# A change to a kernel

A Trainium2 kernel in raw Bass. Each change is traced through the code before it is run; then its result is given, and at the end why.

## The inputs

From the reference program:

~~~python
kernel_name = 'mk_recurrent_d2_jaxref_r8_8e7c6c'
~~~

The reference program's inputs, by name, type and shape:

~~~text
L0_attn_x: float32 [1, 2048, 128]
L0_attn_Wq: float32 [128, 128]
L0_attn_bq: float32 [128]
L0_attn_Wk: float32 [128, 128]
L0_attn_bk: float32 [128]
L0_attn_Wv: float32 [128, 128]
L0_attn_bv: float32 [128]
L0_ffn_Wqkv: float32 [384, 128]
L0_ffn_bqkv: float32 [384]
L0_ffn_Wo: float32 [128, 128]
L0_ffn_bo: float32 [128]
L0_ffn_g1: float32 [128]
L0_ffn_be1: float32 [128]
L0_ffn_g2: float32 [128]
L0_ffn_be2: float32 [128]
L0_ffn_Wg: float32 [8, 128]
L0_ffn_W1: float32 [8, 128, 512]
L0_ffn_b1: float32 [8, 512]
L0_ffn_W2: float32 [8, 512, 128]
L0_ffn_b2: float32 [8, 128]
L1_attn_W_qkv: float32 [128, 384]
L1_attn_W_out: float32 [128, 128]
L1_ffn_g1: float32 [128]
L1_ffn_g2: float32 [128]
L1_ffn_Wq: float32 [128, 128]
L1_ffn_Wkc: float32 [32, 128]
L1_ffn_Wvc: float32 [32, 128]
L1_ffn_Wo: float32 [128, 128]
L1_ffn_Wr: float32 [8, 128]
L1_ffn_expert_bias: float32 [8]
L1_ffn_sW1: float32 [128, 128]
L1_ffn_sW2: float32 [128, 128]
L1_ffn_sW3: float32 [128, 128]
L1_ffn_eW1: float32 [8, 128, 128]
L1_ffn_eW2: float32 [8, 128, 128]
L1_ffn_eW3: float32 [8, 128, 128]
~~~

## The kernel

This version passes the check below. Parts that the changes do not touch are left out, as marked.

~~~python
from contextlib import ExitStack
import concourse.bass as bass
from concourse import mybir
P = 128
T = 2048
NT = T // P
D = 128
F32 = mybir.dt.float32
F32R = mybir.dt.float32r
BF16 = mybir.dt.bfloat16
I32 = mybir.dt.int32
U32 = mybir.dt.uint32
# ... lines 13 to 16 left out
F0 = 512
FC0 = F0 // P
GROUP = 4
WINDOWS = -(-(NT + E0 - 1) // GROUP) * GROUP
GROUPS = WINDOWS // GROUP
# ... lines 22 to 66 left out
    def take(self, *shape):
        words = 1
        for d in shape:
            words *= d
        assert self.at + words <= self.size, (self.at, words, self.size)
        a = self.tensor[:, self.at:self.at + words]
        self.at += words
        names = "abcd"[:len(shape)]
        if len(shape) == 1:
            return a
        return a.rearrange(f"p ({' '.join(names)}) -> p {' '.join(names)}", **dict(zip(names, shape)))
class Link:
    def __init__(self, engine, sem):
        self.engine, self.sem, self.n = engine, sem, 0
# ... lines 81 to 94 left out
def over_tiles(engine, tile, ahead):
    tile(0, 0, first=True, more=ahead < NT)
    tile(1, 1)
    with engine.Fori(1, NT // 2 - 1) as j:
        for parity in range(2):
            tile(j * 2 + parity, parity)
    tile(NT - 2, 0, more=ahead < 2)
    tile(NT - 1, 1, more=False)
# ... lines 103 to 121 left out
def bass_recurrent_two_layers(nc, A, out):
    with ExitStack() as ctx:
        def sb(name, shape, dt=F32):
            return ctx.enter_context(nc.sbuf_tensor(name, shape, dt))
        def sem(name):
            return ctx.enter_context(nc.semaphore(name))
        ps = ctx.enter_context(nc.psum_tensor("ps", [P, 8, 512], F32))
# ... lines 129 to 131 left out
        region = Region(sb("region", [P, REGION]), REGION)
# ... lines 133 to 146 left out
        b1_col = sb("b1_col", [P, E0, FC0])
        w1 = region.take(E0, F0)
        w2 = region.take(E0, FC0, D)
        b2_row = region.take(E0, D)
        ident = sb("ident", [P, P])
        ones = sb("ones", [P, P])
        before = sb("before", [P, P])
        causal = sb("causal", [P, P])
        zeros = sb("zeros", [P, D])
        amask = sb("amask", [P, CS])
        mask4 = sb("mask4", [P, HG])
        ident_b = sb("ident_b", [P, P], BF16)
        amask_b = sb("amask_b", [P, CS], BF16)
        head_blocks = sb("head_blocks", [P, D])
        pair_ones = sb("pair_ones", [P, VZ])
        stats = sb("stats", [P, NT, 6])
        mv = sb("mv", [P, NT, 2])
        vare = sb("vare", [P, NT])
        mhalf = sb("mhalf", [P, NT])
        rstd = sb("rstd", [P, NT])
        lg = sb("lg", [P, NT, E0])
        best = sb("best", [P, NT])
        down_e = sb("down_e", [P, NT, E0])
        onehot = sb("onehot", [P, E0, NT])
        rank = sb("rank", [P, E0, NT])
        upto = sb("upto", [P, E0, NT])
        scanmask = sb("scanmask", [P, E0, NT])
        cnt_i = sb("cnt_i", [P, E0], I32)
        pad = sb("pad", [P, E0])
        end = sb("end", [P, E0])
        base = sb("base", [P, E0])
        slot_f = sb("slot_f", [P, NT])
        slot = sb("slot", [P, NT], U32)
        wstart = sb("wstart", [P, WINDOWS, E0])
        wcmp = sb("wcmp", [P, WINDOWS, E0])
        wexp_f = sb("wexp_f", [P, WINDOWS])
        wexp = sb("wexp", [P, WINDOWS], I32)
        xg = region.take(GROUP, D)
        overlay = region.at
        prob = region.take(2, T)
        probT = region.take(2, 512)
        rmax = sb("rmax", [P, NT])
        nmax = sb("nmax", [P, NT])
        rsum = sb("rsum", [P, NT])
# ... lines 191 to 197 stand in the diff
        yT = xn[:, :, :].rearrange("p t d -> p (t d)")
        wl1 = sb("wl1", [P, 3 * D + D + (D + 2 * DM) + D + E1])
        wq1, wk1, wv1, wout1, wmq, wmo, wr = (wl1[:, a:b] for a, b in cuts([D, D, D, D, D + 2 * DM, D, E1]))
        e13 = sb("e13", [P, ES, 2 * D])
        e2 = sb("e2", [P, ES, D])
        rg1_col = sb("rg1_col", [P, 1])
        rows1 = sb("rows1", [P, D + E1])
        rg2_row, eb_row = (rows1[:, a:b] for a, b in cuts([D, E1]))
        msq = sb("msq", [P, NT])
        rstdq = sb("rstdq", [P, NT])
        shift = sb("shift", [P, NT])
        each_group = [slice(TG * g, TG * (g + 1)) for g in range(NG)]
        region.reset()
        sm = region.take(2, H1, CS)
        p1T = region.take(H1 // 2, P)
        q1T = region.take(T)
        qk = region.take(2, 512)
        region.reset(8192)
        vz = region.take(2, 4 * GC, VZ)
        k4 = region.take(2, GC, HG, CS)
        xsum = region.take(NC)
        xcum = region.take(NC)
        cums = region.take(2, NC)
        mx1 = region.take(2, H1)
        rden = region.take(2 * P)
        kraw = region.take(512)
        region.reset(16384)
        qkv = region.take(NT, D + 2 * DM)
        ka = region.take(NT, M_ROWS)
        crossT = region.take(T)
        qtile2 = region.take(2, HM, M_ROWS)
        o1T = y[:, :, :].rearrange("p t d -> p (t d)")
        region.reset()
        om = region.take(NT, D)
        sp = region.take(SUM_RING, HM * P)
        mxp = region.take(HM, MU // HM)
        negm = region.take(HM)
        oT = region.take(HM * P)
        ol = region.take(HM, DM)
        rsm = region.take(HM)
        region.reset(6144)
        pm = region.take(HELD, 2 * HM * P)
        qmr = sb("qmr", [P, 4, HM * P], F32R)
        qm, qr = qmr[:, 0:2, :], qmr[:, 2:4, :]
        kr = sb("kr", [P, T], F32R)
        ehl = sb("ehl", [P, 2 * ES, 2 * D], F32R)
        xh, xl = kr, qmr
        eh = [ehl[:, e, :] for e in range(ES)]
        el = [ehl[:, ES + e, :] for e in range(ES)]
        region.reset(NT * D)
        lg1 = region.take(NT, E1)
        rw = region.take(NT, E1)
        top1 = region.take(NT, 8)
        topi1 = region.take(NT, 8).bitcast(U32)
        mrow = region.take(NT)
        w12 = region.take(2, NT)
        ix12 = region.take(2, NT)
        iota1 = region.take(NT, E1)
        comb = region.take(NT, ES)
        ctmp = region.take(NT, E1)
        sg = region.take(2, CH)
        h1T = region.take(2, CH)
        s_x = [sem(f"s_x{g}") for g in range(NG)]
        s_w0 = sem("s_w0"); s_rows0 = sem("s_rows0"); s_wexp = sem("s_wexp")
        s_const = sem("s_const"); s_zero = sem("s_zero"); s_zeroed = sem("s_zeroed")
        dve_step = sem("dve_step"); pool_step = sem("pool_step"); act_step = sem("act_step")
        var_ready = [sem(f"var{n}_ready") for n in range(5)]
        rstd_ready = [sem(f"rstd{n}_ready") for n in range(5)]
        xn_ready = sem("xn_ready")
        d_filled = sem("d_filled"); d_drained = sem("d_drained")
        a_filled = sem("a_filled"); a_drained = sem("a_drained")
        y0_ready = sem("y0_ready"); yn_ready = sem("yn_ready")
        y_ready = sem("y_ready"); onehot_ready = sem("onehot_ready")
# ... lines 271 to 277 stand in the diff
        s_w1 = sem("s_w1")
        zn_ready = sem("zn_ready"); z_ready = sem("z_ready"); g_ready = sem("g_ready"); x1_ready = sem("x1_ready")
        xsum_ready = sem("xsum_ready"); mask_ready = sem("mask_ready"); zeros_ready = sem("zeros_ready")
        k0_filled = sem("k0_filled"); k4_ready = sem("k4_ready"); f_filled = sem("f_filled"); f_drained = sem("f_drained")
        s_done = sem("s_done"); half_done = sem("half_done"); s_read = sem("s_read"); mx1_ready = sem("mx1_ready")
        p_ready = sem("p_ready"); p_turned = sem("p_turned"); pT_ready = sem("pT_ready"); pv_done = sem("pv_done")
        rden_ready = sem("rden_ready"); n_ready = sem("n_ready"); high_ready = sem("high_ready"); ka_ready = sem("ka_ready")
        qk_ready = sem("qk_ready"); cv_ready = sem("cv_ready"); o1_ready = sem("o1_ready")
        nx_ready = sem("nx_ready"); wmq_ready = sem("wmq_ready"); rstdq_ready = sem("rstdq_ready"); q_high_ready = sem("q_high_ready"); q_low_ready = sem("q_low_ready")
        mx_filled = sem("mx_filled"); mx_read = sem("mx_read"); m_turned = sem("m_turned")
        tile_ready = sem("tile_ready"); q_turned = sem("q_turned"); qm_ready = sem("qm_ready")
        sum_step = sem("sum_step"); sum_ready = sem("sum_ready"); last_sum_ready = sem("last_sum_ready"); oT_ready = sem("oT_ready"); o_turned = sem("o_turned")
        mr_ready = sem("mr_ready"); st_filled = sem("st_filled"); p_whole = sem("p_whole"); round_done = sem("round_done")
        om_read = sem("om_read"); m_step = sem("m_step")
        eh_ready = sem("eh_ready"); el_ready = sem("el_ready"); xh_ready = sem("xh_ready"); xl_ready = sem("xl_ready")
        rx_ready = sem("rx_ready"); rexp_ready = sem("rexp_ready");
        h13_filled = sem("h13_filled"); sg_ready = sem("sg_ready"); h1T_ready = sem("h1T_ready"); e_filled = sem("e_filled")
        e_read = sem("e_read"); acc_ready = sem("acc_ready"); g1_ready = sem("g1_ready"); prod_ready = sem("prod_ready")
        def window_experts(engine, i):
            _, e = nc.values_load_multi_w_load_instructions(
                wexp[0:1, bass.ds(i * GROUP, GROUP)], engines=(engine,), min_val=0, max_val=E0 - 1,
                skip_runtime_bounds_check_because="wexp is a count of experts, and taken to at most E0 - 1")
            return e
        small = NT // 2
        scores_of = lambda i: ps[:, 4 + (2 * (i % 2) if i < small else 0):8, :].rearrange("p b c -> p (b c)")[:, 0:(i + 1) * P]
        prob_flat = prob.rearrange("p a b -> p (a b)")
        prob_of = lambda i: prob_flat[:, i % 4 * (T // 2):][:, 0:(i + 1) * P] if i < small else prob[:, i % 2, 0:(i + 1) * P]
        def bank(n):
            return ps[:, n, :]
        small = NT // 2
        early_order = [("mha", 0), ("mha", 1), ("mha", 2), ("norm", 0), ("mha", 3), ("project", 0), ("norm", 1), ("norm", 2), ("norm", 3)]
        early_order += [("turn_y", g) for g in range(NG)]
        early_order += [("scores", 0), ("scores", 1), ("logits", 0), ("values", 0), ("scores", 2), ("values", 1), ("ranks", 0)]
        for i in range(2, EARLY):
            if i + 1 < EARLY:
                early_order.append(("scores", i + 1))
            early_order.append(("values", i))
        after = {EARLY + 1: [("added", 0), ("added", 1)],
                 EARLY + 2: [("added", 2), ("added", 3), ("scaled", 0), ("scaled", 1)],
                 EARLY + 3: [("inputs", 0), ("inputs", 1), ("scaled", 2), ("scaled", 3)],
                 EARLY + 4: [("inputs", 2), ("inputs", 3), ("gate", 0), ("gate", 1), ("gate", 2), ("gate", 3)],
                 EARLY + 5: [("gated", 0), ("gated", 1), ("gated", 2), ("xn1", 0), ("xn1", 1), ("xn1", 2)],
                 EARLY + 6: [("gated", 3), ("xn1", 3)]}
        late_order = [("scores", EARLY)]
# ... lines 322 to 342 left out
        for i in range(NT + 2):
            more = beside.get(i, [])
            if i < NT:
                chunk_order.append(("chunk_scores", i))
            chunk_order += more[0:1]
# ... lines 348 to 353 left out
            chunk_order += more[1:2]
# ... lines 355 to 360 left out
            chunk_order += more[2:]
# ... lines 362 to 376 left out
        def _(sp):
# ... lines 378 to 386 left out
            sp.dma_start(w1[:, :, :], A["w1"]).then_inc(s_wexp, 16)
            sp.dma_start(b1_col[:, :, :], A["b1"]).then_inc(s_wexp, 16)
            sp.dma_start(w2[:, :, :, :], A["w2"]).then_inc(s_wexp, 16)
            sp.dma_start(b2_row[:, :, :], A["b2"].partition_broadcast(P)).then_inc(s_wexp, 16)
# ... lines 391 to 398 left out
            sp.dma_start(xg[:, :, :], rin[:, 0:GROUP, :]).then_inc(xg_loaded, 16)
            with sp.Fori(1, GROUPS) as i:
                sp.wait_ge(xg_turned, i)
                sp.dma_start(xg[:, :, :], rin[:, bass.ds(i * GROUP, GROUP), :]).then_inc(xg_loaded, 16)
                sp.wait_ge(og_ready, i * GROUP)
                sp.dma_start(rout[:, bass.ds((i - 1) * GROUP, GROUP), :], og[:, :, :]).then_inc(og_stored, 16)
            sp.wait_ge(og_ready, GROUPS * GROUP)
            sp.dma_start(rout[:, (GROUPS - 1) * GROUP:GROUPS * GROUP, :], og[:, :, :]).then_inc(og_stored, 16)
            sp.wait_ge(og_stored, 16 * GROUPS)
# ... lines 408 to 414 left out
        def _(pool):
            link = Link(pool, pool_step)
            pool.memset(zeros[:, :], 0.0).then_inc(s_zero, 1)
            link.mark(pool.memset(ident[:, :], 0.0))
# ... lines 419 to 422 left out
            link.mark(pool.affine_select(out=ident[:, :], in_=ident[:, :], compare_op=ALU.not_equal, fill=1.0,
# ... lines 424 to 435 left out
            def inverse_deviation(n, g, eps):
                r = each_group[g]
                pool.wait_ge(var_ready[n], TG * (g + 1))
                link(pool.tensor_scalar(vare[:, r], mv[:, r, 1], eps, None, ALU.add))
# ... lines 440 to 445 left out
            def inverse_root(n, g, eps):
# ... lines 447 to 449 left out
                link(pool.tensor_tensor(msq[:, r], msq[:, r], mv[:, r, 1], ALU.add))
                link(pool.tensor_scalar(vare[:, r], msq[:, r], eps, None, ALU.add))
# ... lines 452 to 455 left out
            for g, r in enumerate(each_group):
                pool.wait_ge(xn_ready, TG * (g + 1))
                pool.tensor_tensor(y[:, r, :], xn[:, r, :], rows(bo_row, TG), ALU.add).then_inc(y0_ready, 1)
# ... lines 459 to 468 left out
            link.mark(pool.tensor_copy(ident_b[:, :], ident[:, :]))
# ... lines 470 to 493 left out
            pool.wait_ge(og_stored, 16 * GROUPS)
# ... lines 495 to 508 left out
            link(pool.tensor_scalar(msq[:, :], msq[:, :], 1e-6, None, ALU.add))
# ... lines 510 to 540 left out
            def cross_added(g):
                pool.wait_ge(cv_ready, g + 1)
                pool.wait_ge(n_ready, 2 * g + 2)
                pool.tensor_tensor(o1T[:, tokens(g)], o1T[:, tokens(g)], crossT[:, tokens(g)], ALU.add).then_inc(o1_ready, 1)
# ... lines 545 to 548 left out
            def whole_sum(i, p, first):
# ... lines 550 to 555 left out
                ins = pool.tensor_tensor(o, held(tiles[0]), held(tiles[1]), ALU.add)
                if len(tiles) == 3:
# ... lines 558 to 560 left out
                    ins = pool.tensor_tensor(o, o, held(tiles[2]), ALU.add)
                ins.then_inc(sum_ready, 1)
            cross_added(NG - 1)
            def shared_tile(i, parity, first=False, more=True):
# ... lines 565 to 574 left out
        def _(dve):
# ... lines 576 to 606 left out
            def residual(g):
# ... lines 608 to 610 left out
                dve.tensor_tensor(y[:, each_group[g], :], bank(k % 2).rearrange("p (t d) -> p t d", t=TG),
                                  y[:, each_group[g], :], ALU.add).then_inc(d_drained, 1)
                dve.wait_ge(d_drained, k + 1)
                variances(1, g, y)
            def norm(g):
# ... lines 616 to 618 left out
                dve.tensor_tensor(y[:, r, :], y[:, r, :], rows(be1_row, TG), ALU.add).then_inc(y_ready, TG)
# ... lines 620 to 631 left out
            def places(_):
# ... lines 633 to 636 left out
                fl = lambda a: a[:, :, :].rearrange("p e t -> p (e t)")
                link(dve.tensor_tensor_scan(fl(upto), fl(scanmask), bank(k % 2)[:, NT * E0:2 * NT * E0], 0.0, ALU.mult, ALU.add))
                link(dve.tensor_tensor(rank[:, :, :], upto[:, :, :], of_tile, ALU.subtract))
                link(dve.tensor_tensor(rank[:, :, :], rank[:, :, :], in_tile, ALU.add))
                dve.sem_inc(d_drained, 1)
                link(dve.tensor_scalar(cnt_i[:, :], upto[:, :, NT - 1], float(P - 1), None, ALU.add))
                sh = P.bit_length() - 1
                link(dve.tensor_scalar(cnt_i[:, :], cnt_i[:, :], sh, sh, ALU.logical_shift_right, ALU.logical_shift_left))
                link(dve.tensor_copy(pad[:, :], cnt_i[:, :]))
                link(dve.tensor_tensor_scan(end[:, :], ones[:, 0:E0], pad[:, :], 0.0, ALU.mult, ALU.add))
                link(dve.tensor_tensor(base[:, :], end[:, :], pad[:, :], ALU.subtract))
                link(dve.tensor_tensor(rank[:, :, :], rank[:, :, :], base[:, :].unsqueeze(2).broadcast_to([P, E0, NT]), ALU.add))
                link(dve.tensor_tensor(rank[:, :, :], rank[:, :, :], onehot[:, :, :], ALU.mult))
                link(dve.tensor_reduce(slot_f[:, :], rank[:, :, :].rearrange("p e t -> p t e"), AX.X, ALU.add))
                dve.tensor_copy(slot[:, :], slot_f[:, :]).then_inc(slot_ready, 1)
                link(dve.tensor_tensor(wcmp[:, :, :], end[:, :].unsqueeze(1).broadcast_to([P, WINDOWS, E0]), wstart[:, :, :], ALU.is_le))
                link(dve.tensor_reduce(wexp_f[:, :], wcmp[:, :, :], AX.X, ALU.add))
                dve.tensor_scalar(wexp[:, :], wexp_f[:, :], float(E0 - 1), None, ALU.min).then_inc(wexp_ready, 1)
            def row_max(i):
                dve.wait_ge(score_done, i + 1)
                s = scores_of(i)
                diag = s[:, P * i:P * (i + 1)]
                link(dve.tensor_tensor(diag, diag, causal[:, :], ALU.add))
                link(dve.tensor_reduce(rmax[:, i:i + 1], s, AX.X, ALU.max))
                dve.tensor_scalar(nmax[:, i:i + 1], rmax[:, i:i + 1], -float(D) ** -0.5, None, ALU.mult).then_inc(nmax_ready, 1)
            def attention_out(i):
                k = attention_fill["values", i]
                dve.wait_ge(prob_ready, i + 1)
                link(dve.reciprocal(rinv[:, i:i + 1], rsum[:, i:i + 1]))
                dve.wait_ge(d_filled, k + 1)
                dve.scalar_tensor_tensor(out=s0[:, i, :], in0=bank(k % 2)[:, 0:D], scalar=rinv[:, i:i + 1], in1=bv_row,
                                         op0=ALU.mult, op1=ALU.add).then_inc(d_drained, 1)
            turned_y = lambda g: drain(attention_fill["turn_y", g], yT[:, 512 * g:512 * (g + 1)])
            steps = dict(scores=row_max, values=attention_out, mha=residual, norm=norm, turn_y=turned_y, logits=router, ranks=places)
            for stage, i in early_order:
                if stage in steps:
                    steps[stage](i)
            dve.wait_ge(s_wexp, 64)
            dve.wait_ge(wexp_ready, 1)
            def rows_turned(i):
                dve.wait_ge(xg_turned, i + 1)
                if not isinstance(i, int) or i > 0:
                    dve.wait_ge(h_done, i * GROUP)
# ... lines 680 to 698 stand in the diff
                mix(i)
            mix(GROUPS - 1, more=False)
            def experts_added(g):
                r = each_group[g]
                dve.wait_ge(gathered[g], 16 * TG)
                link(dve.tensor_tensor(moe[:, r, :], y[:, r, :], moe[:, r, :], ALU.add))
                variances(2, g, moe)
            def gate_inputs(g):
                r = each_group[g]
                dve.wait_ge(zn_ready, TG * (g + 1))
                link(dve.tensor_tensor(moe[:, r, :], moe[:, r, :], rows(g2_row, TG), ALU.mult))
                dve.tensor_tensor(moe[:, r, :], moe[:, r, :], rows(be2_row, TG), ALU.add).then_inc(z_ready, 1)
            def gated(g):
                r = each_group[g]
                dve.wait_ge(g_ready, g + 1)
                dve.wait_ge(d_drained, attention_fill["values", TG * g + TG - 1] + 1)
                link(dve.tensor_tensor(moe[:, r, :], moe[:, r, :], s0[:, r, :], ALU.mult))
                dve.tensor_tensor(x[:, r, :], x[:, r, :], moe[:, r, :], ALU.add).then_inc(x1_ready, 1)
                dve.wait_ge(x1_ready, g + 1)
                variances(3, g, x)
            steps = dict(scores=row_max, values=attention_out, added=experts_added, inputs=gate_inputs, gated=gated)
            for stage, i in late_order:
                if stage in steps:
                    steps[stage](i)
            def drain1(stage, g, dst, src):
                dve.wait_ge(f_filled, fill_of[stage, g] + 1)
                return dve.tensor_copy(dst, src)
            def turned1(g):
                drain1("turn1", g, xnT[:, tokens(g)], bank(1)).then_inc(f_drained, 1)
            def queries1(g):
                drain1("q1", g, q1T[:, tokens(g)], bank(1)).then_inc(f_drained, 1)
            def values1(g):
                if g >= 2:
                    dve.wait_ge(pv_done, TG * (g - 1))
                else:
                    dve.wait_ge(zeros_ready, 1)
                drain1("v1", g, vz[CS:P, g % 2, :, :].rearrange("p n (x h d) -> p n x h d", x=3, h=2)[:, :, 0:3:2, 1, :],
                       bank(1)[CS:P, :].rearrange("p (n e d) -> p n e d", e=2, d=D1)).then_inc(f_drained, 1)
            def high_keys(g):
                r = each_group[g]
                dve.wait_ge(f_drained, drained_by["qkv", 2 * g + 1])
                dve.tensor_copy(ka[:, r, 0:DM].bitcast(F32R), qkv[:, r, D:D + DM]).then_inc(high_ready, 1)
            def keys_turned(g):
                drain1("kaT", g, kr[0:M_ROWS, tokens(g)], bank(1)[0:M_ROWS, :]).then_inc(f_drained, 1)
            def chunk_sums(_):
                dve.wait_ge(f_drained, drained_by["turn1", 3])
                link(dve.tensor_reduce(xsum[:, :], xnT[:, :].rearrange("p (c s) -> p c s", s=CS), AX.X, ALU.add))
                link(dve.tensor_scalar(xsum[:, :], xsum[:, :], 1.0 / CS, None, ALU.mult))
                link(dve.tensor_tensor_scan(xcum[:, :], ones[:, 0:NC], xsum[:, :], 0.0, ALU.mult, ALU.add))
# ... lines 748 to 753 left out
            def cross_weighted(g):
                dve.wait_ge(f_drained, drained_by["cross", g])
                c_ = crossT[:, tokens(g)].rearrange("p (c s) -> p c s", s=CS)
                dve.scalar_tensor_tensor(out=c_, in0=c_, scalar=1.0,
                                         in1=cums[:, 1, GC * g:GC * (g + 1)].unsqueeze(2).broadcast_to([P, GC, CS]),
                                         op0=ALU.add, op1=ALU.mult).then_inc(cv_ready, 1)
# ... lines 760 to 793 left out
            def last_sum(i):
                dve.wait_ge(round_done, i * NR + NR - SUM_RING)
                dve.wait_ge(p_whole, i * PAIRS + PAIRS)
                dve.tensor_tensor(sp[:, (NR - 1) % SUM_RING, :], pm[:, (PAIRS - 1) % HELD, 0:HM * P],
                                  pm[:, (PAIRS - 1) % HELD, HM * P:2 * HM * P], ALU.add).then_inc(last_sum_ready, 1)
            OSTEPS = 3
            def shared_out(i):
# ... lines 801 to 804 left out
                dve.tensor_reduce(ol[:, :, :], parts, AX.X, ALU.add).then_inc(om_read, 1)
# ... lines 806 to 821 left out
            def shared_tile(i, parity, first=False, more=True):
# ... lines 823 to 841 left out
            for g in range(NG + 1):
                if g < NG:
# ... lines 844 to 846 left out
                    dve.tensor_tensor(xn[:, r, :], bank(k % 2).rearrange("p (t d) -> p t d", t=TG), xn[:, r, :],
                                      ALU.add).then_inc(d_drained, 1)
# ... lines 849 to 859 left out
            dve.tensor_tensor(lg1[:, :, :], bank(k % 2)[:, 0:NT * E1].rearrange("p (t e) -> p t e", t=NT),
                              eb_row.unsqueeze(1).broadcast_to([P, NT, E1]), ALU.add).then_inc(d_drained, 1)
# ... lines 862 to 866 left out
            link(dve.tensor_reduce(mrow[:, :], rw[:, :, :], AX.X, ALU.add))
# ... lines 868 to 882 left out
            link(dve.tensor_scalar(w12[:, 0, :], w12[:, 1, :], 1.0, None, ALU.add))
# ... lines 884 to 889 left out
            link(dve.tensor_tensor(comb[:, :, 0:E1], comb[:, :, 0:E1], ctmp[:, :, :], ALU.add))
# ... lines 891 to 896 left out
            def add_expert(j, e):
# ... lines 898 to 900 left out
                for t in range(q_):
# ... lines 902 to 905 left out
                    dve.scalar_tensor_tensor(out=a_, in0=bank(4 + e % 2)[:, t * P:(t + 1) * P], scalar=c_, in1=a_,
                                             op0=ALU.mult, op1=ALU.add).then_inc(e_read, 1)
            def finish(j):
# ... lines 909 to 912 left out
                dve.tensor_tensor(y[:, some, :], y[:, some, :], x[:, some, :], ALU.add).then_inc(fin_ready, 1)
# ... lines 914 to 924 left out
            with dve.Fori(1, NCH) as j:
# ... lines 926 to 928 left out
        def _(act):
# ... lines 930 to 932 left out
            def projected(n):
                for g in range(4):
                    k = A_FILLS["proj"] + 4 * n + g
                    act.wait_ge(a_filled, k + 1)
                    if n < 3:
                        act.activation(dst[n][:, 512 * g:512 * (g + 1)], bank(2 + k % 2), ACT.Identity,
                                       bias=cols0[:, n:n + 1], scale=1.0).then_inc(a_drained, 1)
                    else:
                        act.activation(v[:, 4 * g:4 * g + 4, :].rearrange("p t d -> p (t d)"), bank(2 + k % 2),
                                       ACT.Copy).then_inc(a_drained, 1)
            def normalise(n, g, src, dst, ready):
                act.wait_ge(rstd_ready[n], g + 1)
                for t in range(TG * g, TG * (g + 1)):
                    act.activation(dst[:, t, :], src[:, t, :], ACT.Identity, bias=shift[:, t:t + 1],
                                   scale=rstd[:, t:t + 1]).then_inc(ready, 1)
            projected(0)
            projected(1)
            normalise(1, 0, y, y, yn_ready)
            normalise(1, 1, y, y, yn_ready)
            projected(2)
            normalise(1, 2, y, y, yn_ready)
            normalise(1, 3, y, y, yn_ready)
            projected(3)
            def exponents(i):
                act.wait_ge(nmax_ready, i + 1)
                if i >= small:
                    act.wait_ge(d_filled, attention_fill["values", i - 2] + 1)
                elif i >= 4:
                    act.wait_ge(d_filled, attention_fill["values", i - 4] + 1)
                act.activation(prob_of(i), scores_of(i), ACT.Exp, bias=nmax[:, i:i + 1], scale=float(D) ** -0.5,
                               accum_out=rsum[:, i:i + 1]).then_inc(prob_ready, 1)
            turn = [A_FILLS["turn"]]
            def turned(i, blocks):
                for b in blocks:
                    k = turn[0]
                    n = min(4, i + 1 - b) * P
                    act.wait_ge(a_filled, k + 1)
                    act.activation(probT[:, k % 2, 0:n], bank(2 + k % 2)[:, 0:n], ACT.Copy).then_inc(a_drained, 1)
                    turn[0] += 1
            waiting = []
            def score(i):
                waiting.append(i)
                if i < 2 or i == EARLY:
                    exponents(waiting.pop())
            def value(i):
                blocks = range(0, i + 1, 4)
                turned(i, blocks[:2])
                while waiting:
                    exponents(waiting.pop(0))
                turned(i, blocks[2:])
            steps = dict(scores=score, values=value)
# ... lines 984 to 994 stand in the diff
                act.activation(moe[:, r, :], moe[:, r, :], ACT.Silu).then_inc(g_ready, 1)
            steps = dict(scores=score, values=value, gate=gate,
                         scaled=lambda g: normalise(2, g, moe, moe, zn_ready),
                         xn1=lambda g: normalise(3, g, x, xn, xn_ready))
            for stage, i in late_order:
                if stage in steps:
                    steps[stage](i)
            def keys1(g):
                if g == 0:
                    act.wait_ge(mask_ready, 1)
                    act.wait_ge(k0_filled, 1)
                    for h in range(HG):
                        ins = act.activation(k4[:, 0, :, h, :], bank(2).rearrange("p (c s) -> p c s", s=CS), ACT.Copy,
                                             scale=mask4[:, h:h + 1])
                    ins.then_inc(k4_ready, 1)
                    return
                act.wait_ge(f_filled, fill_of["k1", g] + 1)
                if g >= 2:
                    act.wait_ge(k4_ready, g)
                act.activation(kraw[:, :], bank(1), ACT.Copy).then_inc(f_drained, 1)
            def values1(g):
                act.wait_ge(f_filled, fill_of["v1", g] + 1)
                if g >= 2:
                    act.wait_ge(pv_done, TG * (g - 1))
                else:
                    act.wait_ge(zeros_ready, 1)
                act.activation(vz[0:CS, g % 2, :, :].rearrange("p n (x h d) -> p n x h d", x=3, h=2)[:, :, 0:3:2, 0, :],
                               bank(1)[0:CS, :].rearrange("p (n e d) -> p n e d", e=2, d=D1), ACT.Copy).then_inc(f_drained, 1)
            def projected1(u):
                W3 = D + 2 * DM
                act.wait_ge(rstdq_ready, 1)
                act.wait_ge(f_filled, fill_of["qkv", u] + 1)
                for n in range(2):
                    ins = act.activation(qkv[:, 2 * u + n, :], bank(1)[:, W3 * n:W3 * (n + 1)], ACT.Copy,
                                         scale=rstdq[:, 2 * u + n:2 * u + n + 1])
                ins.then_inc(f_drained, 1)
            def expert_halves(n):
                for e in range(3 * n, 3 * n + 3):
                    act.activation(eh[e], e13[:, e, :], ACT.Copy).then_inc(eh_ready, 1)
            def cross(g):
                act.wait_ge(f_filled, fill_of["cross", g] + 1)
                act.activation(crossT[:, tokens(g)], bank(1), ACT.Tanh, scale=0.5 * SC1).then_inc(f_drained, 1)
            def chunk_exponents(i):
                act.wait_ge(s_read, i + 1)
                act.activation(sm[:, i % 2, :, :], sm[:, i % 2, :, :], ACT.Exp, scale=SC1).then_inc(p_ready, 1)
            def chunk_turned(i):
# ... lines 1041 to 1043 left out
                act.activation(p1T[:, :, :], ps[:, 2:4, :].rearrange("p b (n c) -> p (b n) c", c=P), ACT.Copy).then_inc(pT_ready, 1)
                if i + 1 < NT:
                    chunk_exponents(i + 1)
            def queries(i, parity, first=False):
# ... lines 1048 to 1050 left out
                act.activation(qm[0:R_ROWS, parity, :], bank(7)[0:R_ROWS, :], ACT.Copy).then_inc(qm_ready, 1)
            def maxima(i, parity):
                act.wait_ge(m_turned, i + 1)
                act.activation(qr[0:M_ROWS, parity, :], bank(7)[0:M_ROWS, :], ACT.Copy).then_inc(mr_ready, 1)
# ... lines 1055 to 1069 left out
            def sums(i):
# ... lines 1071 to 1073 left out
                act.activation(oT[:, :], bank(6), ACT.Copy).then_inc(oT_ready, 1)
            def query_tile(i, parity, first=False):
# ... lines 1076 to 1078 left out
                act.activation(qtile2[:, parity, :, 0:DM].bitcast(F32R), q, ACT.Copy).then_inc(q_high_ready, 1)
                act.activation(qtile2[:, parity, :, DM:2 * DM].bitcast(F32R), q, ACT.Copy).then_inc(tile_ready, 1)
            def first_queries(i):
                act.wait_ge(f_filled, fill_of["query", i] + 1)
                act.activation(qm[0:R_ROWS, i, :], bank(1)[0:R_ROWS, :], ACT.Copy).then_inc(f_drained, 1)
# ... lines 1084 to 1093 left out
            def shared_tile(i, parity, first=False, more=True):
                if still(i, 2):
                    query_tile(i + 2, parity)
                for k in range(PAIRS):
# ... lines 1098 to 1102 left out
                    if k == TURN_SLOT // 2 and more:
# ... lines 1104 to 1106 left out
            for g in range(4):
                k = A_FILLS["s1"] + g
                act.wait_ge(a_filled, k + 1)
                act.activation(s0[:, 4 * g:4 * g + 4, :].rearrange("p t d -> p (t d)"), bank(2 + k % 2), ACT.Copy).then_inc(a_drained, 1)
            for j in range(NCH):
                act.wait_ge(d_drained, D_FILLS["nx2T"] + j + 1)
                act.activation(xh[:, CH * j:CH * (j + 1)], xnT[:, CH * j:CH * (j + 1)], ACT.Copy).then_inc(xh_ready, 1)
# ... lines 1114 to 1131 left out
            with act.Fori(1, NCH) as j:
# ... lines 1133 to 1135 left out
        def _(pe):
# ... lines 1137 to 1145 left out
            def turn(k0, src, ready):
                for g in range(4):
                    o = d_fill(k0 + g)
                    for t in range(4 * g, 4 * g + 4):
                        if ready is not None:
                            pe.wait_ge(ready, t + 1)
                        ins = pe.transpose(o[:, P * (t % 4):P * (t % 4 + 1)], src[:, t, :], ident[:, :])
# ... lines 1153 to 1174 left out
            def turn_y(g):
                o = d_fill(attention_fill["turn_y", g])
                pe.wait_ge(y_ready, TG * (g + 1))
                for t in range(4 * g, 4 * g + 4):
                    ins = pe.transpose(o[:, P * (t % 4):P * (t % 4 + 1)], y[:, t, :], ident[:, :])
# ... lines 1180 to 1200 left out
                    pe.wait_ge(prob_ready, i - 1)
                for c in range(0, n, 512):
                    m = min(512, n - c)
                    ins = pe.matmul(scores_of(i)[:, c:c + m], qT[:, P * i:P * (i + 1)], kT[:, c:c + m], start=True, stop=True)
                ins.then_inc(score_done, 1)
            def turn_probs(i, b):
                k = turns[0]
                o = a_fill(k)
                if b == 0:
                    pe.wait_ge(prob_ready, i + 1)
                for j in range(b, min(b + 4, i + 1)):
                    ins = pe.transpose(o[:, P * (j - b):P * (j - b + 1)], prob_of(i)[:, P * j:P * (j + 1)], ident[:, :])
                ins.then_inc(a_filled, 1)
                turns[0] += 1
                return k
            def weigh(i, b, k, o):
                pe.wait_ge(a_drained, k + 1)
                for j in range(b, min(b + 4, i + 1)):
                    ins = pe.matmul(o[:, 0:D], probT[:, k % 2, P * (j - b):P * (j - b + 1)], v[:, j, :],
                                    start=(j == 0), stop=(j == i))
                if b + 4 > i:
                    ins.then_inc(d_filled, 1)
            def values(i):
                o = d_fill(attention_fill["values", i])
                last = None
                for b in range(0, i + 1, 4):
                    k = turn_probs(i, b)
                    if last is not None:
                        weigh(i, *last, o)
                    last = (b, k)
                weigh(i, *last, o)
            steps = dict(scores=scores, values=values, mha=mha, project=project, turn_y=turn_y, logits=logits, ranks=ranks)
            for stage, i in early_order:
                if stage in steps:
                    steps[stage](i)
            pe.wait_ge(wexp_ready, 1)
            pe.wait_ge(s_wexp, 64)
            pe.wait_ge(d_drained, attention_fill["values", EARLY - 1] + 1)
            pe.wait_ge(prob_ready, EARLY)
            def turn_window_rows(i):
                pe.wait_ge(xg_loaded, i * 16 + 16)
                if not isinstance(i, int) or i > 0:
                    pe.wait_ge(xgT_ready, i)
# ... lines 1244 to 1278 stand in the diff
                mix(i)
            mix(GROUPS - 1, more=False)
            pe.wait_ge(og_ready, GROUPS * GROUP)
            for stage, i in late_order:
                if stage in steps:
                    steps[stage](i)
            pe.wait_ge(s_w1, 80)
            pe.wait_ge(d_drained, D_FILLS["attention"] + len(attention_fill))
            pe.wait_ge(a_drained, A_FILLS["turn"] + sum(i // 4 + 1 for i in range(NT)))
            pe.wait_ge(prob_ready, NT)
            pe.wait_ge(mask_ready, 1)
            def fill(stage, g):
                pe.wait_ge(f_drained, drained_before[stage, g])
                return bank(1)
            def turn_next(g):
                o = fill("turn1", g)
                for t in range(TG):
                    pe.wait_ge(xn_ready, NT + TG * g + t + 1)
                    ins = pe.transpose(o[:, P * t:P * (t + 1)], xn[:, TG * g + t, :], ident[:, :])
                ins.then_inc(f_filled, 1)
            def keys1(g):
                if g == 0:
                    pe.wait_ge(f_drained, drained_by["turn1", 0])
                    pe.matmul(bank(2), wk1, xnT[:, tokens(0)], start=True, stop=True).then_inc(k0_filled, 1)
                    return
                pe.matmul(fill("k1", g), wk1, xnT[:, tokens(g)], start=True, stop=True).then_inc(f_filled, 1)
            def queries1(g):
                pe.matmul(fill("q1", g), wq1, xnT[:, tokens(g)], start=True, stop=True).then_inc(f_filled, 1)
            def values1(g):
                o = fill("v1", g)
                heads = wv1.rearrange("p (m h d) -> p m h d", h=2, d=D1)
                for c in range(GC):
                    for h in range(2):
                        ins = pe.matmul(o[CS * h:CS * (h + 1), CS * c:CS * (c + 1)], xnT[:, CS * (GC * g + c):CS * (GC * g + c + 1)],
                                        heads[:, :, h, :], start=True, stop=True)
                ins.then_inc(f_filled, 1)
            def project1(u):
                W3 = D + 2 * DM
                o = fill("qkv", u)
                pe.wait_ge(wmq_ready, 1)
                for n in range(2):
                    ins = pe.matmul(o[:, W3 * n:W3 * (n + 1)], xnT[:, P * (2 * u + n):P * (2 * u + n + 1)], wmq, start=True, stop=True)
                ins.then_inc(f_filled, 1)
            def turn_keys(g):
                o = fill("kaT", g)
                pe.wait_ge(ka_ready, 2 * g + 2)
                for t in range(TG):
                    ins = pe.transpose(o[0:M_ROWS, P * t:P * (t + 1)], ka[:, TG * g + t, :], ident[:, :])
# ... lines 1327 to 1358 left out
            def chunk_turn(i):
# ... lines 1360 to 1363 left out
                for n in range(H1 // 2):
                    ins = pe.transpose(ps[:, 2 + n // 4, P * (n % 4):P * (n % 4 + 1)], flat[:, P * n:P * (n + 1)], ident[:, :])
# ... lines 1366 to 1386 left out
            def turn1(k0, src, ready, first):
                for g in range(4):
                    o = d_fill(k0 + g)
                    for t in range(4 * g, 4 * g + 4):
                        if ready is not None:
                            pe.wait_ge(ready, first + t + 1)
                        ins = pe.transpose(o[:, P * (t % 4):P * (t % 4 + 1)], src[:, t, :], ident[:, :])
                    ins.then_inc(d_filled, 1)
            def turn_queries(i, parity, first=False):
# ... lines 1396 to 1399 left out
                for h in range(HM):
                    ins = pe.transpose(bank(7)[0:R_ROWS, P * h:P * (h + 1)], qtile2[:, parity, h, 0:R_ROWS], ident[:, :])
                ins.then_inc(q_turned, 1)
            def turn_maxima(i, parity):
# ... lines 1404 to 1408 left out
                for h in range(HM):
                    ins = pe.transpose(bank(7)[0:M_ROWS, P * h:P * (h + 1)], qtile2[:, parity, h, :], ident[:, :])
# ... lines 1411 to 1444 left out
            def turn_rows(i):
# ... lines 1446 to 1449 left out
                for h in range(HM):
                    ins = pe.transpose(bank(7)[:, h * P:(h + 1) * P], oT[:, h * P:(h + 1) * P], ident[:, :])
                ins.then_inc(o_turned, 1)
            def first_queries(i):
# ... lines 1454 to 1456 left out
                for h in range(HM):
                    ins = pe.transpose(o[0:R_ROWS, P * h:P * (h + 1)], qtile2[:, i, h, 0:R_ROWS], ident[:, :])
# ... lines 1459 to 1476 left out
            def shared_tile(i, parity, first=False, more=True):
                for t in range(NT):
# ... lines 1479 to 1486 left out
                    if t == TURN_SLOT and more:
# ... lines 1488 to 1550 left out
            with pe.Fori(1, NCH) as j:
                mixture(j)
def layouts(np, i):
    c = np.ascontiguousarray
    a = {k: np.asarray(v) for k, v in i.items()}
    D_ = a["L0_attn_Wq"].shape[0]
    return dict(
# ... lines 1558 to 1562 left out
        w1=c(a["L0_ffn_W1"].transpose(1, 0, 2)),
        b1=c(a["L0_ffn_b1"].reshape(8, 4, 128).transpose(2, 0, 1)),
        w2=c(a["L0_ffn_W2"].reshape(8, 4, 128, D_).transpose(2, 0, 1, 3)),
# ... lines 1566 to 1586 left out
~~~

## The check

Each version is built for the chip and then run in the instruction-level simulator with its race detector on. The run must end, and the outputs must be finite and agree with the reference within bounds. A version can fail by a data race, a semaphore race, a deadlock, NaN or inf, wrong values, a read of memory that it has not written, or a refusal by the build. The simulator fills memory that was never written with NaN and refuses most reads of bytes that still belong to an earlier tile.

## Change 1, to the kernel above

~~~diff
--- before.py
+++ after.py
@@ -191,7 +191,7 @@
         rinv = sb("rinv", [P, NT])
         region.reset(overlay)
         xgT = region.take(GROUP, P)
-        hb = region.take(GROUP, F0)
+        w1s = region.take(GROUP, F0)
         hT = region.take(GROUP, F0)
         og = sb("og", [P, GROUP, D])
         moe = vfT[:, :].rearrange("p (t d) -> p t d", t=NT)
@@ -271,7 +271,7 @@
         slot_ready = sem("slot_ready"); scattered = sem("scattered"); wexp_ready = sem("wexp_ready")
         score_done = sem("score_done"); nmax_ready = sem("nmax_ready"); prob_ready = sem("prob_ready")
         xg_loaded = sem("xg_loaded"); xg_turned = sem("xg_turned"); xgT_ready = sem("xgT_ready")
-        h_done = sem("h_done"); hb_ready = sem("hb_ready"); h_turned = sem("h_turned"); hT_ready = sem("hT_ready")
+        h_done = sem("h_done"); even_ready = sem("even_ready"); odd_ready = sem("odd_ready"); w1s_ready = sem("w1s_ready")
         o_done = sem("o_done"); og_ready = sem("og_ready"); og_stored = sem("og_stored")
         gathered = [sem(f"gathered{g}") for g in range(NG)]
         s_out = sem("s_out"); fin_ready = sem("fin_ready")
@@ -680,19 +680,20 @@
                 dve.tensor_copy(xgT[:, :, :], bank(0).rearrange("p (b d) -> p b d", b=GROUP)).then_inc(xgT_ready, 1)
             def mix(i, first=False, more=True):
                 e = window_experts(mybir.EngineType.DVE, i)
-                for b in range(GROUP):
-                    dve.wait_ge(h_turned, i * GROUP + b + 1)
+                for b in (0, 2):
+                    dve.wait_ge(h_done, i * GROUP + b + 1)
                     for c in range(FC0):
-                        ins = dve.tensor_scalar(hT[:, b, c * P:(c + 1) * P], bank(6 + b % 2)[:, c * P:(c + 1) * P],
+                        ins = dve.tensor_scalar(hT[:, b, c * P:(c + 1) * P], bank(2 + b)[:, c * P:(c + 1) * P],
                                                 b1_col[:, e[b], c:c + 1], 0.0, ALU.add, ALU.max)
-                    ins.then_inc(hT_ready, 1)
-                    if b == 1 and more:
-                        rows_turned(i + 1)
+                    ins.then_inc(even_ready, 1)
+                if more:
+                    rows_turned(i + 1)
                 if not first:
                     dve.wait_ge(og_stored, i * 16)
-                dve.wait_ge(o_done, i + 1)
                 for b in range(GROUP):
-                    dve.tensor_tensor(og[:, b, :], bank(1)[:, b * D:(b + 1) * D], b2_row[:, e[b], :], ALU.add).then_inc(og_ready, 1)
+                    if b % 2 == 0:
+                        dve.wait_ge(o_done, i * 2 + b // 2 + 1)
+                    dve.tensor_tensor(og[:, b, :], bank(1 + 5 * (b // 2))[:, b * D:(b + 1) * D], b2_row[:, e[b], :], ALU.add).then_inc(og_ready, 1)
             rows_turned(0)
             mix(0, first=True)
             with dve.Fori(1, GROUPS - 1) as i:
@@ -984,11 +985,28 @@
             for stage, i in early_order:
                 if stage in steps:
                     steps[stage](i)
-            with act.Fori(0, GROUPS) as i:
+            def odd_windows(i, first=False):
+                e = window_experts(mybir.EngineType.Activation, i)
+                if not first:
+                    act.wait_ge(o_done, i * 2)
+                for b in (1, 3):
+                    act.wait_ge(h_done, i * GROUP + b + 1)
+                    for c in range(FC0):
+                        ins = act.activation(hT[:, b, c * P:(c + 1) * P], bank(2 + b)[:, c * P:(c + 1) * P], ACT.Relu,
+                                             bias=b1_col[:, e[b], c:c + 1])
+                    ins.then_inc(odd_ready, 1)
+            def weights_copied(i):
+                e = window_experts(mybir.EngineType.Activation, i)
                 for b in range(GROUP):
-                    act.wait_ge(h_done, i * GROUP + b + 1)
-                    act.activation(hb[:, b, :], bank(2 + b), ACT.Copy).then_inc(hb_ready, 1)
-            act.wait_ge(o_done, GROUPS)
+                    act.activation(w1s[:, b, :], w1[:, e[b], :], ACT.Copy).then_inc(w1s_ready, 1)
+            act.wait_ge(s_wexp, 64)
+            act.wait_ge(wexp_ready, 1)
+            weights_copied(0)
+            odd_windows(0, first=True)
+            with act.Fori(1, GROUPS) as i:
+                weights_copied(i)
+                odd_windows(i)
+            act.wait_ge(o_done, GROUPS * 2)
             def gate(g):
                 r = each_group[g]
                 act.wait_ge(z_ready, g + 1)
@@ -1244,35 +1262,35 @@
                 for b in range(GROUP):
                     ins = pe.transpose(bank(0)[:, b * D:(b + 1) * D], xg[:, b, :], ident[:, :])
                 ins.then_inc(xg_turned, 1)
-            def turn_hidden(i, b):
-                pe.wait_ge(hb_ready, i * GROUP + b + 1)
-                if b >= 2:
-                    pe.wait_ge(hT_ready, i * GROUP + b - 1)
+            def hidden_turned(i, b):
+                pe.wait_ge(w1s_ready, i * GROUP + b + 1)
                 for c in range(FC0):
-                    ins = pe.transpose(bank(6 + b % 2)[:, c * P:(c + 1) * P], hb[:, b, c * P:(c + 1) * P], ident[:, :])
-                ins.then_inc(h_turned, 1)
+                    ins = pe.matmul(bank(2 + b)[:, c * P:(c + 1) * P], w1s[:, b, c * P:(c + 1) * P], xgT[:, b, :],
+                                    start=True, stop=True)
+                ins.then_inc(h_done, 1)
             def second_products(i, b, e):
-                pe.wait_ge(hT_ready, i * GROUP + b + 1)
+                if b % 2 == 0:
+                    pe.wait_ge(even_ready, i * 2 + b // 2 + 1)
+                else:
+                    pe.wait_ge(odd_ready, i * 2 + b // 2 + 1)
                 for c in range(FC0):
-                    ins = pe.matmul(bank(1)[:, b * D:(b + 1) * D], hT[:, b, c * P:(c + 1) * P], w2[:, e[b], c, :],
+                    ins = pe.matmul(bank(1 + 5 * (b // 2))[:, b * D:(b + 1) * D], hT[:, b, c * P:(c + 1) * P], w2[:, e[b], c, :],
                                     start=(c == 0), stop=(c == FC0 - 1))
-                return ins
+                if b % 2 == 1:
+                    ins.then_inc(o_done, 1)
             def mix(i, first=False, more=True):
                 e = window_experts(mybir.EngineType.PE, i)
                 pe.wait_ge(xgT_ready, i + 1)
+                for b in range(3):
+                    hidden_turned(i, b)
                 if not first:
                     pe.wait_ge(og_ready, i * GROUP)
-                for b in range(GROUP):
-                    pe.matmul(bank(2 + b), xgT[:, b, :], w1[:, e[b], :], start=True, stop=True).then_inc(h_done, 1)
-                turn_hidden(i, 0)
-                turn_hidden(i, 1)
+                second_products(i, 0, e)
+                hidden_turned(i, 3)
                 if more:
                     turn_window_rows(i + 1)
-                for b in range(GROUP):
-                    ins = second_products(i, b, e)
-                    if b + 2 < GROUP:
-                        turn_hidden(i, b + 2)
-                ins.then_inc(o_done, 1)
+                for b in range(1, GROUP):
+                    second_products(i, b, e)
             turn_window_rows(0)
             mix(0, first=True)
             with pe.Fori(1, GROUPS - 1) as i:
~~~

### Trace

1. The diff, hunk by hunk.
 - Buffers: `hb` [P, GROUP, F0] becomes `w1s`, same shape and region place.
 - Semaphores: `hb_ready`, `h_turned`, `hT_ready` go; `even_ready`, `odd_ready`, `w1s_ready` come. The number of semaphores is unchanged.
 - DVE `mix`: handles only b = 0, 2, from banks 2 and 4, into `hT`. `rows_turned(i + 1)` follows both. `og` comes from bank 1 (b 0, 1) and bank 6 (b 2, 3), with `o_done` at two per group.
 - ACT: copies `w1[:, e[b], :]` into `w1s`, and does bias and Relu for b = 1, 3 from banks 3 and 5. The closing wait is `o_done` at `GROUPS * 2`.
 - PE: `hidden_turned` makes the transposed hidden tile directly in bank 2+b; second products go to banks 1 and 6; the order of calls changes.

2. Shapes. `pe.matmul(bank(2 + b)[:, c*P:...], w1s[:, b, c*P:...], xgT[:, b, :])` gives lhsT.T @ rhs: lhsT is [D, 128 hidden], rhs is [D, 128 rows], so the output is [hidden, rows]. That is the layout that the removed transposes produced. `b1_col[:, e[b], c:c+1]` is per hidden partition, as needed for both `tensor_scalar` add/max and `activation` Relu. `second_products` takes lhsT `hT` [hidden, rows] and rhs `w2` [hidden, D], giving [rows, D]. Four 128-column outputs fill one 512-word bank. Columns `b*D` for b = 2, 3 are 256 to 511 of bank 6. The arithmetic agrees.

3. Accumulation flags. The Trainium skill's PSUM page says that a `first_mm` clears bits for the whole bank, not data. In bank 1, b = 0 finishes c = 3 before b = 1 starts at c = 0; no two groups are open at once. In bank 6 the order is b = 2, then 3. In banks 2 to 5 each slice is a single start/stop matmul. Nothing is lost.

4. Aliasing at the first trip. `region.reset(overlay)` puts `xgT` at words 0-511, `w1s` at 512-2559, `hT` at 2560-4607. `prob` holds 0-4095 and `probT` 4096-5119. Formerly ACT wrote `hb` only after `h_done`. Now `weights_copied(0)` waits only for `s_wexp` and `wexp_ready`. Can PE still be reading `prob`? ACT's last early step is `value(EARLY - 1)`; its `turned` calls go over every block, each with `act.wait_ge(a_filled, k + 1)`. `a_filled` is raised by the last transpose of that block, and the skill states that PE matmuls complete in program order. Every early read of `prob` is therefore finished before `w1s` is written. The race does not occur.

5. `hT[:, 3, :]` is at 4096-4607, exactly `probT` slot 0. ACT writes it after `h_done` 4, raised after all early `weigh` matmuls on PE. Slots 0 and 2 by DVE, and 1 by ACT, lie over `prob` and also follow `h_done`. Those writes are ordered.

6. Banks at the first trip. Before `turn_window_rows(0)` PE waits for `prob_ready` EARLY and for the last early `d_drained`; the first covers score reads in banks 4 to 7, the second banks 0 and 1. Banks 2 and 3 were drained by ACT, and each `weigh` waits for `a_drained` k + 1. Bank 6 is among the score banks. All free.

7. Sequence for i = 0. ACT raises `w1s_ready` to 4. PE waits for `xgT_ready` 1, does b = 0, 1, 2, and `h_done` reaches 3. DVE passes 1 and 3, and `even_ready` reaches 2. ACT passes 2 for b = 1, and `odd_ready` becomes 1. PE does second product 0 (`even_ready` 1), hidden 3 (`h_done` 4), and turns the next rows with `xgT_ready` 1. ACT then raises `odd_ready` to 2. DVE's `rows_turned(1)` needs `xg_turned` 2 and `h_done` 4, both available without DVE. PE second products 1, 2, 3 need odd 1, even 2, odd 2; `o_done` becomes 1, then 2. DVE adds `og` to 4. No circular wait.

8. Middle trip, i = 5. PE hidden needs `xgT_ready` 6 (made in DVE's `mix(4)`) and `w1s_ready` 21 to 24. `og_ready` 20 comes at the end of DVE's `mix(4)`. ACT's odd step needs `o_done` 10, the end of PE's group 4. DVE needs `og_stored` 80; SP's trip 5 needs `xg_turned` 5 and `og_ready` 20, then stores group 4. All these come from work earlier than the waiter's. The last group omits the next rows consistently in PE and DVE, and ACT's Fori runs through GROUPS - 1.

9. Is `w1s` overwritten while PE reads it? ACT enters `weights_copied(5)` after `odd_windows(4)`, whose b = 3 waited for `h_done` 20: all four hidden products of group 4 are complete. Closed by `act.wait_ge(h_done, i * GROUP + b + 1)`.

10. Is `hT` overwritten while PE reads it? Odd slots wait for `o_done` 10, covering second products through (4, 3). Even slots have no `o_done` wait before them in the new `mix`, but DVE's `mix(4)` ended after its b = 2 wait for `o_done` 4*2 + 2 = 10. Ordered.

11. Hidden banks in the steady state. Hidden (5, 0..3) writes banks 2 to 5. Second products (4, 2) waited for `even_ready` 10 and (4, 3) for `odd_ready` 10, after the DVE and ACT reads. Moving the `og_ready` wait behind three hidden products matters only for banks 1 and 6, first written after it. DVE reads bank 1 after `o_done` 11 while PE writes bank 6; bank 6 is read only after `o_done` 12. During hidden 3 into bank 5, DVE may read 4 and ACT 3. No shared bank.

12. `xgT` and bank 0. `rows_turned(6)` waits for `h_done` 24, so all group-5 readers of `xgT` are complete. PE's next transpose into bank 0 waits for `xgT_ready`.

13. Semaphores. `even_ready` is raised only by DVE, `odd_ready` and `w1s_ready` only by ACT, `h_done` and `o_done` only by PE. Each increment sits on the last instruction of its work. No two incrementers meet a single wait.

14. Operands. ACT may read PSUM and SBUF and write SBUF; bias as a [P, 1] pointer is legal per the skill, and Relu is in every table set. ACT now loads expert registers in two functions, traced four times in all, against three for DVE and PE. Whether the builder objects to a register-held bias offset or the register count is not shown; nothing printed points to it.

15. Leaving the loop. ACT waits for `o_done` `GROUPS * 2`, the exact total, before late exponents reuse `prob`. PE waits for `og_ready` `GROUPS * GROUP`, after all reads of banks 1 and 6; its own odd and even waits cover 2 to 5.

16. Weighing. No fault was found. The riskiest access is the first `w1s` write over `prob`, closed by ACT's `a_filled` waits in `turned`; the steady overwrite is closed by `h_done`. The forecast is a pass, with some doubt left for build limits on ACT.

Verdict before the run: it passes the check (chance of passing: 83 in 100).

### Result

The version passed the check. It also gave the right result on a Trainium2 chip.

## Why change 1 passed

A near version failed with a data race:

~~~text
PsumBankConflict: PSUM bank conflict (core 0): DVE READ(ps) and the earlier PE WRITE(ps) both use PSUM bank 1, partitions 0-31, and nothing orders them: the earlier instruction is PE instruction #235 and engine DVE is only synchronized with PE instructions through #227.
Prior Instruction I-4559 :  PE Matmult out=[dt.float32@ps_set+768:[[4096, 128], [1, 128]]] in=[dt.float32@region_set:R[PE_tmp_4557][[24576, 128], [1, 128]], dt.float32@region_set+21888:[[24576, 128], [1, 128]]] start_tensor_calc=False stop_tensor_calc=True tile_size=(128, 128) tile_position=(0, 0)  update:S[o_done]++1
[cut]
~~~

From that version to this one:

~~~diff
--- before.py
+++ after.py
@@ -692,6 +692,7 @@
                     dve.wait_ge(og_stored, i * 16)
                 for b in range(GROUP):
-                    dve.wait_ge(o_done, i * GROUP + b + 1)
-                    dve.tensor_tensor(og[:, b, :], bank(1)[:, b * D:(b + 1) * D], b2_row[:, e[b], :], ALU.add).then_inc(og_ready, 1)
+                    if b % 2 == 0:
+                        dve.wait_ge(o_done, i * 2 + b // 2 + 1)
+                    dve.tensor_tensor(og[:, b, :], bank(1 + 5 * (b // 2))[:, b * D:(b + 1) * D], b2_row[:, e[b], :], ALU.add).then_inc(og_ready, 1)
             rows_turned(0)
             mix(0, first=True)
@@ -988,5 +989,5 @@
                 e = window_experts(mybir.EngineType.Activation, i)
                 if not first:
-                    act.wait_ge(o_done, i * GROUP)
+                    act.wait_ge(o_done, i * 2)
                 for b in (1, 3):
                     act.wait_ge(h_done, i * GROUP + b + 1)
@@ -1006,5 +1007,5 @@
                 weights_copied(i)
                 odd_windows(i)
-            act.wait_ge(o_done, GROUPS * GROUP)
+            act.wait_ge(o_done, GROUPS * 2)
             def gate(g):
                 r = each_group[g]
@@ -1274,7 +1275,8 @@
                     pe.wait_ge(odd_ready, i * 2 + b // 2 + 1)
                 for c in range(FC0):
-                    ins = pe.matmul(bank(1)[:, b * D:(b + 1) * D], hT[:, b, c * P:(c + 1) * P], w2[:, e[b], c, :],
+                    ins = pe.matmul(bank(1 + 5 * (b // 2))[:, b * D:(b + 1) * D], hT[:, b, c * P:(c + 1) * P], w2[:, e[b], c, :],
                                     start=(c == 0), stop=(c == FC0 - 1))
-                ins.then_inc(o_done, 1)
+                if b % 2 == 1:
+                    ins.then_inc(o_done, 1)
             def mix(i, first=False, more=True):
                 e = window_experts(mybir.EngineType.PE, i)
~~~

The most fragile spot is the hand-over of the second products from PE to DVE. DVE now reads the products for the first half of `og` from PSUM while PE is still computing the second half.

The PSUM page of the Trainium skill states the deciding rule: a TensorE write and a VectorE read of one bank and quadrant at the same time collide, even at disjoint columns. Two lines respect it here. `bank(1 + 5 * (b // 2))` puts b = 0, 1 in bank 1 and b = 2, 3 in bank 6. `if b % 2 == 1:` raises `o_done` only when a bank's pair is complete, and DVE waits for `i * 2 + b // 2 + 1`. The bank's next writes wait for `og_ready`.

The near version kept all four products in `bank(1)` and raised `o_done` after each. The message shows PE writing at `ps_set+768`: 768 - 512 = 256 = 2 * D, so this is b = 2, and the instruction carries the `o_done` increment. The conflicting DVE read is that of b = 0, allowed by an earlier increment. The kernel before the change also used only bank 1, but DVE waited for `o_done` at `i + 1`, raised once after all four products.

The trace in hindsight. Step 11 decided it: DVE reads bank 1 at `o_done` 11 while PE writes bank 6, and bank 6 is read only after 12. Steps 9 and 10 rightly closed the reuse of `w1s` and `hT`.

One phrase in step 7 is false as written: "both available without DVE". `xg_turned` 2 and `h_done` 4 lie behind PE's waits for `xgT_ready` 1 and `even_ready` 1; DVE raises both. They are already raised when DVE enters `rows_turned(1)`, so no cycle follows.

Step 14 left open the builder's view of the bias offset and the registers; the build and the chip result settle that. Step 4 rests on the printed end of `early_order`, with the value of `EARLY` left out.

Step 8 wrongly calls i = 5 a middle trip, and step 12 names a `rows_turned(6)` that never runs. `layouts` reshapes for 8 experts, so `WINDOWS` is 24 and `GROUPS` is 6: the middle trips are 1 to 4, and i = 5 is the last group, with `more=False`. The same relations hold for the real middle trips, so the verdict stands.

To carry over. When a change lets VectorE drain part of a TensorE result earlier, check that each wait covers every TensorE write to the whole PSUM bank in that quadrant until the read ends, not only the columns read.
